# A change to a kernel

A Trainium2 kernel in raw Bass. Each change is traced through the code before it is run; then its result is given, and at the end why.

## The inputs

The reference program's inputs, by name, type and shape:

~~~text
L0_attn_a_x: float32 [2, 1024, 128]
L0_attn_a_time_maa_x: float32 [1, 1, 128]
L0_attn_a_time_maa_w: float32 [1, 1, 128]
L0_attn_a_time_maa_k: float32 [1, 1, 128]
L0_attn_a_time_maa_v: float32 [1, 1, 128]
L0_attn_a_time_maa_r: float32 [1, 1, 128]
L0_attn_a_maa_w1: float32 [128, 128]
L0_attn_a_maa_w2: float32 [4, 32, 128]
L0_attn_a_decay_w1: float32 [128, 64]
L0_attn_a_decay_w2: float32 [64, 128]
L0_attn_a_time_decay: float32 [1, 1, 128]
L0_attn_a_time_faaaa: float32 [1, 16, 1, 1, 8]
L0_attn_a_Wr: float32 [128, 128]
L0_attn_a_Wk: float32 [128, 128]
L0_attn_a_Wv: float32 [128, 128]
L0_attn_a_Wo: float32 [128, 128]
L0_attn_a_ln_g: float32 [128]
L0_attn_a_ln_b: float32 [128]
L0_attn_b_w_qkv: float32 [3072, 128]
L0_attn_b_w_out: float32 [128, 1024]
L0_attn_b_b_out: float32 [128]
L0_ffn_gate_w: float32 [128, 32]
L0_ffn_shared_gate_w: float32 [128, 256]
L0_ffn_shared_up_w: float32 [128, 256]
L0_ffn_shared_down_w: float32 [256, 128]
L0_ffn_routed_gate_w: float32 [32, 128, 256]
L0_ffn_routed_up_w: float32 [32, 128, 256]
L0_ffn_routed_down_w: float32 [32, 256, 128]
~~~

## The kernel

This version passes the check below. Parts that the changes do not touch are left out, as marked.

~~~python
from contextlib import ExitStack
from dataclasses import dataclass
import concourse.bass as bass
from concourse import mybir
F32 = mybir.dt.float32
BF16 = mybir.dt.bfloat16
I32 = mybir.dt.int32
U32 = mybir.dt.uint32
ALU = mybir.AluOpType
ACT = mybir.ActivationFunctionType
AX = mybir.AxisListType.X
P = 128
C = 128
BATCH = 2
SEQ = 1024
TOK = BATCH * SEQ
TILES = TOK // P
CHUNK = 512
CT = CHUNK // P
STEPS = TOK // CHUNK
HALVES = SEQ // CHUNK
EPS = 1e-5
ARENA = 23808
BACK_AT = ARENA - TOK
HEADS_A = 16
N_A = C // HEADS_A
DECAY = 64
MIX = 32
HEADS_B = 16
D_B = 64
PAIRS = HEADS_B * D_B // P
LEVELS = 5
QK = 3 * CHUNK
TILES_B = QK // P
EXPERTS = 32
INNER = 256
WROW = 2 * INNER + INNER // P * C
SLOT_ROWS = 32
# ... lines 39 to 44 stand in the diff
TABLE = EXPERTS * HALF_TILES
WARM_FIRST, WARM_BETWEEN = 2, 1
assert SLOTS >= TOK // SLOT_ROWS + EXPERTS - 1 and RUNS % 8 == 0
CONST = {}
_at = 0
for _n, _w in [("ident", P), ("half", TILES), ("head_ones", P), ("later", P), ("expert_rank", EXPERTS),
               ("tile_reset", EXPERTS * TILES), ("slot_no", SLOTS), ("tile_start", TILES),
               ("mask_causal", 32), ("mask_block", 32), ("pick", N_A * P)]:
    CONST[_n] = (_at, _w)
    _at += _w
CONST_COLS = _at
class Chain:
    def __init__(self, eng, sem):
        self.eng, self.sem, self.n, self.moving = eng, sem, 0, 0
    def __call__(self, ins):
        ins.then_inc(self.sem, 1)
        self.n += 1
        self.eng.wait_ge(self.sem, self.moving + self.n)
    def enter(self, i, per):
        self.moving, self.start, self.per = i * per, self.n, per
    def leave(self, times):
        assert self.n - self.start == self.per, (self.n - self.start, self.per)
        self.moving, self.n = 0, self.start + self.per * times
def hybrid_block(nc, w, out):
    with ExitStack() as ctx:
        def sb(name, shape, dt=F32):
            return ctx.enter_context(nc.sbuf_tensor(name, shape, dt))
        def sem(name):
            return ctx.enter_context(nc.semaphore(name))
        psum = ctx.enter_context(nc.psum_tensor("psum", [P, 8 * 512], F32))
        bank = [psum[:, i * 512:i * 512 + 512] for i in range(8)]
        experts = sb("experts", [P, EXPERTS * WROW])
        x_tok = sb("x_tok", [P, TOK])
        const = sb("const", [P, CONST["pick"][0]])
        vectors = sb("vectors", [P, 9])
        gate_w = sb("gate_w", [P, EXPERTS])
        shared_up = sb("shared_up", [P, 2 * INNER])
        shared_down = sb("shared_down", [P, INNER // P * C])
        zeros = sb("zeros", [P, C])
        place_col = sb("place_col", [P, 2])
        spare = sb("spare", [P, RUNS])
        exact_bf = sb("exact_bf", [P, 2 * P], BF16)
        ones_bf, later_bf = exact_bf[:, 0:P], exact_bf[:, P:2 * P]
        attend_bf = sb("attend_bf", [P, 2 * P], BF16)
        mask_bf, pair_bf = attend_bf[:, 0:P], attend_bf[:, P:2 * P]
        masks = sem("masks")
        stat = sb("stat", [P, 4 * CT])
        arena = sb("arena", [P, ARENA])
        used = [0]
        def carve(n):
            at = used[0]
            used[0] += n
            assert used[0] <= ARENA, used[0]
            return arena[:, at:at + n]
        def constant(name):
            at, width = CONST[name]
            return const[:, at:at + width]
        ident = constant("ident")
        (maa_x, maa_w, maa_k, maa_v, maa_r, t_decay, faaaa, ln_g, ln_b) = (vectors[:, i:i + 1] for i in range(9))
        sorted_x = [nc.dram_tensor(f"sorted_x{k}", (RUNS * P, ROW), F32, kind="Internal").ap() for k in range(2)]
        y_tok = nc.dram_tensor("y_tok", (TOK + RUNS * P, C), F32, kind="Internal").ap()
        loaded, loaded_later, loaded_turned = sem("loaded"), sem("loaded_later"), sem("loaded_turned")
        loaded_x, loaded_experts = [sem(f"loaded_x{c}") for c in range(STEPS)], sem("loaded_experts")
        loaded_weights = sem("loaded_weights")
        ids = sem("ids")
        zero_row, zeroed, stored = sem("zero_row"), sem("zeroed"), sem("stored")
        dve_chain, act_chain, pool_chain = sem("dve_chain"), sem("act_chain"), sem("pool_chain")
        ln_var, ln_rstd = sem("ln_var"), sem("ln_rstd")
        def tiles_of(ap):
            return ap.rearrange("p (a b) -> p a b", b=C)
        def over(col):
            return col.unsqueeze(2).to_broadcast([P, CT, C])
        mean, var, rstd = (stat[:, CT * i:CT * i + CT] for i in range(3))
        def norm_first(dve, chain, src, centred, square):
            chain(dve.reduce_sum(mean, src, AX))
            chain(dve.scalar_tensor_tensor(tiles_of(centred), over(mean), -1.0 / C, src, ALU.mult, ALU.add))
            chain(dve.tensor_tensor(square, centred, centred, ALU.mult))
            chain(dve.reduce_sum(var, tiles_of(square), AX))
            dve.tensor_scalar(var, var, 1.0 / C, EPS, ALU.mult, ALU.add).then_inc(ln_var, 1)
        def norm_last(dve, centred, target, n):
# ... lines 125 to 144 left out
        a_bn, a_stats = carve(CT * 6), [[carve(2 * CT) for _ in range(STEPS)] for _ in range(2)]
        a_rstd, a_shift = ([[carve(CT) for _ in range(STEPS)] for _ in range(2)] for _ in range(2))
        a_xn, a_yn = carve(CHUNK), carve(CHUNK)
        F_ROWS_AT, F_SMALL_AT = used[0], ARENA - 400
        a_x = [carve(CHUNK + 1) for _ in range(2)]
        a_xx, a_mix, a_th = carve(CHUNK), carve(CHUNK), carve(CHUNK)
        a_t = [carve(CHUNK) for _ in range(4)]
        F_ROWS_END = used[0]
        a_d = carve(CHUNK)
        a_k, a_v, a_r = ([carve(CHUNK) for _ in range(2)] for _ in range(3))
        TABLES_AT = used[0]
        a_kv = [carve(CHUNK) for _ in range(4)]
        TABLES_END = used[0]
        a_g = [carve(CHUNK) for _ in range(4)]
        a_state = carve(N_A * (CHUNK + 1)).rearrange("p (m t) -> p m t", m=N_A)
        a_ruk, a_diag, a_y, a_ynt = (carve(CHUNK) for _ in range(4))
        assert used[0] <= F_SMALL_AT, used[0]
        s = {n: sem("a_" + n) for n in (
            "heads weights mixers turned_v spread rows_in rows decay_in decay_mean decay_exp var rstd shift var_y rstd_y shift_y xn xt xs xx "
# ... lines 164 to 173 left out
        def a_pe(pe):
# ... lines 175 to 220 left out
            def spread_rows(c, q):
                if q == 0:
                    pe.wait_ge(s["rows"], 1)
# ... lines 224 to 229 left out
                for j in range(HALF):
                    if q == 0 and j == HALF - 1:
                        pe.wait_ge(s["mix"], min(c + 2, STEPS))
                    rows = slice(32 * j, 32 * j + 32)
                    i = pe.matmul(WIDE[j][:, :], a_rows[rows, q * P:q * P + P], a_v[c % 2][rows, :], start=True, stop=True)
# ... lines 235 to 272 left out
            def warm(columns, times=1):
                for _ in range(times):
# ... lines 275 to 299 left out
            def keep_busy(c, n):
                after(pe, s["y"], c)
                for _ in range(n):
                    pe.matmul(YB[:, :], ident, wrkvo, start=True, stop=True)
            def keep_busy_last(n):
                pe.wait_ge(s["kv"], N_A * STEPS)
                for _ in range(n):
# ... lines 307 to 370 left out
        def a_act(act):
# ... lines 372 to 457 left out
            def heads_and_rows():
# ... lines 459 to 461 left out
                act.activation(a_rows, DECAYS[:, 0:2 * P], ACT.Copy).then_inc(s["rows"], 1)
            def masks_in():
                act.wait_ge(loaded_later, LATER_LOADS * 16)
                act.wait_ge(masks, 1)
                for n, name in enumerate(("mask_causal", "mask_block")):
                    for j in range(4):
                        rows, at = slice(32 * j, 32 * j + 32), 64 * n + j % 2 * 32
                        act.activation(mask_bf[rows, at:at + 32], constant(name)[rows, :], ACT.Copy)
# ... lines 470 to 613 left out
        def a_dve(dve):
# ... lines 615 to 669 left out
            def own_rows():
# ... lines 671 to 675 left out
                chain(dve.tensor_scalar(spare[:, :], constant("slot_no")[:, 0:RUNS], float(P), float(TOK), ALU.mult, ALU.add))
# ... lines 677 to 743 left out
        f_gated = [carve(CHUNK) for _ in range(2)]
        f_h = [carve(CHUNK) for _ in range(2)]
        f_slot_col, f_slot_row = carve(1), carve(SLOTS)
# ... lines 747 to 766 left out
        f_picks = [carve(TABLE) for _ in range(2)] + [carve(HALF_TILES)]
# ... lines 768 to 773 left out
        f_slot_at, f_row = sb("slot_at", [P, SLOTS], I32), sb("row", [P, TILES], U32)
        f_to = sb("to", [P, RUNS], U32)
        f_gx = [carve(ROW) for _ in range(8)]
        f_gxt = [carve(P) for _ in range(2)]
        f_sg, f_sh = ([a[:, i * INNER:i * INNER + INNER] for i in range(2)] for a in f_gated)
        f_sht = [f_h[0][:, i * INNER:i * INNER + INNER] for i in range(2)]
        f_gy = [carve(C) for _ in range(4)]
        f_w = [carve(WROW) for _ in range(6)]
        f_w_act, f_w_dve = ([carve(WROW) for _ in range(5)] for _ in range(2))
        assert used[0] <= F_SMALL_AT, used[0]
        EARLY, EARLY_TILES, EARLY_AT = 2, 2 * CT, used[0] - WROW
# ... lines 785 to 795 left out
        f_bn, f_stats = carve(CT * 6), [carve(2 * CT) for _ in range(STEPS)]
        f_rstd, f_shift = ([carve(CT) for _ in range(STEPS)] for _ in range(2))
# ... lines 798 to 800 left out
        signals = ("ids shift xn xn_last xt xt_copied logits best scored scaled counts placed slot_col slot_row rows shared gated h y_shared down "
                   "gx_t gxt gu sg sh sh_t sht y y_copied to w_act w_dve").split()
        t = {n: sem("f_" + n) for n in signals}
        PER = {n: RUNS for n in signals}
        PER.update({n: STEPS for n in "shift xn xt xt_copied logits best scaled y_shared down".split()})
        PER.update(shift=STEPS - 1, xn=STEPS - 1)
        PER.update({n: 2 for n in "ids counts placed".split()})
        PER.update(scored=3)
        PER.update({n: 1 for n in "xn_last slot_col slot_row rows".split()})
        PER.update(shared=4 * STEPS, gated=2 * STEPS, h=2 * STEPS)
# ... lines 811 to 816 left out
        def rows_bank(k, c):
            if k == 0:
                return bank[(2, 1, 1, 0)[c]]
            return ring("rows", c, 0) if c < EARLY else bank[c % 2]
        def logits_bank(k, c, chunks=1):
            if k == 1 and c < EARLY:
                return ring("logits", c, 0)[:, 0:CT * EXPERTS]
            at = c % 2 * CT * EXPERTS if k == 1 else 0
            return (bank[0] if k == 1 else rows_bank(k, c))[:, at:at + chunks * CT * EXPERTS]
# ... lines 826 to 868 left out
        def route(dve, chain, k, c, chunks, between=lambda: None):
# ... lines 870 to 888 left out
            at = c % 2 * CT
            dve.tensor_tensor(one_hot_of(c // 2).rearrange("p (e i) -> p i e", e=EXPERTS)[:, at:at + chunks * CT, :],
# ... lines 891 to 906 left out
        def front_scale(pool, k, c):
            front_done(pool, k, "xt", c + 1)
            front_done(pool, k, "scored", 2 if c < EARLY else 3)
            rows = rows_of(k, c)
            pool.tensor_tensor(rows, rows, part_of(f_score, c).unsqueeze(2).to_broadcast([P, CT, C]), ALU.mult)\
# ... lines 912 to 955 left out
            before, a = half_of(k, 0), half_of(k, 1)
            front_done(dve, k, "counts", 2)
            start = by(a.counts)[:, :, 0]
            chain(dve.tensor_tensor(start, start, before.over, ALU.add))
            chain(dve.tensor_tensor_scan(a.upto, tile_reset, a.counts, 0.0, ALU.mult, ALU.add))
            whole_slots(dve, chain, a)
            chain(dve.tensor_tensor_scan(a.taken, a.slots, zeros[:, 0:EXPERTS], before.taken[:, EXPERTS - 1:EXPERTS],
                                         ALU.add, ALU.add))
            chain(dve.tensor_tensor(a.first, a.taken, a.slots, ALU.subtract))
            chain(dve.tensor_tensor(a.jump, a.first, before.taken, ALU.subtract))
            chain(dve.tensor_tensor(a.place, a.upto, a.rank, ALU.add))
            chain(dve.scalar_tensor_tensor(by(a.upto), by(a.place), 0.0, spread(a.jump), ALU.is_ge, ALU.mult))
            chain(dve.tensor_tensor(a.place, a.place, a.upto, ALU.add))
            chain(dve.tensor_tensor(by(a.place), by(a.place), spread(before.taken), ALU.add))
            row_numbers(dve, chain, a, 1)
            chain(dve.tensor_scalar(before.cmp[:, 0:EXPERTS], before.taken, place_col[:, 1:2], None, ALU.is_le))
            chain(dve.reduce_sum(before.cmp[:, EXPERTS:], before.cmp[:, 0:EXPERTS], AX))
            chain(dve.scalar_tensor_tensor(before.cmp[:, EXPERTS:], before.cmp[:, EXPERTS - 1:EXPERTS], -float(EXPERTS), before.cmp[:, EXPERTS:],
                                           ALU.mult, ALU.add))
            chain(dve.tensor_scalar(before.cmp[:, 0:EXPERTS], a.taken, place_col[:, 1:2], None, ALU.is_le))
            chain(dve.reduce_sum(f_slot_col, before.cmp, AX))
            dve.tensor_scalar(f_slot_col, f_slot_col, EXPERTS - 1.0, None, ALU.min).then_inc(t["slot_col"], 1)
        LATE = (1, 1)
        def shared_in(pe, k, c):
            front_done(pe, k, "h", 2 * c)
            for n in (0, 2, 1, 3):
                pe.matmul(bank[2 + n][:, :], shared_up[:, n * P:n * P + P], turned_rows(k, c),
                          start=True, stop=True).then_inc(t["shared"], 1)
        def shared_out(pe, k, c):
            front_done(pe, k, "h", 2 * c + 2)
            front_done(pe, k, "down", c)
            front_done(pe, k, "placed", 1)
            for i in range(CT):
                for half in range(2):
                    mm = pe.matmul(bank[6][:, i * C:i * C + C], f_h[half][:, i * P:i * P + P],
                                   shared_down[:, half * C:half * C + C], start=(half == 0), stop=(half == 1))
            mm.then_inc(t["y_shared"], 1)
        def gate_shared(act, k, c, n):
            front_done(act, k, "shared", 4 * c + 2 * n + 1)
            front_done(act, k, "h", 2 * (c - 1) + n + 1)
            act.activation(f_gated[n], bank[2 + n][:, :], ACT.Silu).then_inc(t["gated"], 1)
        def product_shared(dve, k, c):
            front_done(dve, k, "y_shared", c)
            for n in range(2):
                front_done(dve, k, "shared", 4 * c + 2 * n + 2)
                front_done(dve, k, "gated", 2 * c + n + 1)
                dve.tensor_tensor(f_h[n], f_gated[n], bank[4 + n][:, :], ALU.mult).then_inc(t["h"], 1)
        def add_shared(dve, k, c):
            chunk = x_tok[:, c * CHUNK:c * CHUNK + CHUNK]
            front_done(dve, k, "y_shared", c + 1)
            dve.tensor_tensor(chunk, chunk, bank[6][:, :], ALU.add).then_inc(t["down"], 1)
        def f_pe(pe, k):
            def done(eng, name, count):
                if count > 0:
                    eng.wait_ge(t[name], PER[name] * k + count)
            late = LATE[k]
            if k == 0:
                front_logits(pe, k, 2)
                for _ in range(4):
                    pe.matmul(rows_bank(k, 3)[:, :], ident, shared_up[:, :], start=True, stop=True)
                front_turn(pe, k, 3)
                front_logits(pe, k, 3)
                shared_out(pe, k, 0)
            else:
                front_turn(pe, k, 2)
                front_turn(pe, k, 3)
                front_logits(pe, k, 2)
                front_logits(pe, k, 3)
                shared_out(pe, k, 0)
            count_tokens(pe, k, 1)
            shared_in(pe, k, late)
            done(pe, "slot_col", 1)
            pe.matmul(bank[7][0:1, 0:P], f_slot_col, ident, start=True, stop=True).then_inc(t["slot_row"], 1)
            shared_out(pe, k, late)
            for c in range(late + 1, STEPS):
                shared_in(pe, k, c)
                shared_out(pe, k, c)
            done(pe, "placed", 2)
            done(pe, "down", STEPS)
            done(pe, "rows", 1)
# ... lines 1036 to 1042 stand in the diff
            def turn_in(s):
                pe.wait_ge(slot_in[s % 8], 16 * (RUNS // 8 * k + s // 8 + 1))
# ... lines 1045 to 1052 stand in the diff
                    mm = pe.matmul(bank[2 + s % 2][rows, :], f_gxt[s % 2][:, rows], weights, start=True, stop=True)
                mm.then_inc(t["gu"], 1)
            def turn_h(s):
                done(pe, "sh", s + 1)
                for half in range(2):
                    part = slice(half * P, half * P + P)
                    mm = pe.transpose(bank[4 + s % 2][:, part], f_sh[s % 2][:, part], ident)
# ... lines 1060 to 1066 stand in the diff
                        mm = pe.matmul(bank[6 + s % 2][SLOT_ROWS * j:SLOT_ROWS * j + SLOT_ROWS, 0:C], f_sht[s % 2][:, rows],
# ... lines 1068 to 1077 stand in the diff
                    down(s - 2)
                if 0 <= s - 1 < RUNS:
                    turn_h(s - 1)
        def f_act(act, k):
            def done(eng, name, count):
                if count > 0:
                    eng.wait_ge(t[name], PER[name] * k + count)
            if k == 0:
                front_copy(act, k, 3)
            else:
                gate_shared(act, k, 0, 0)
                front_norm(act, k, 2)
                gate_shared(act, k, 0, 1)
                front_copy(act, k, 2)
                front_copy(act, k, 3)
            front_score(act, k, 1)
            for c in range(LATE[k], STEPS):
                for n in range(2):
                    gate_shared(act, k, c, n)
            def copy_in(s):
                done(act, "gx_t", s + 1)
                done(act, "gu", s - 1)
                act.activation(f_gxt[s % 2], bank[s % 2][:, 0:P], ACT.Copy).then_inc(t["gxt"], 1)
            def gate(s):
                done(act, "gu", s + 1)
                done(act, "sh", s - 1)
                act.activation(f_sg[s % 2], bank[2 + s % 2][:, 0:INNER], ACT.Silu).then_inc(t["sg"], 1)
            def copy_y(s):
                done(act, "y", s + 1)
                after(act, returned[s % 4], 16 * (RUNS // 4 * k + s // 4))
# ... lines 1108 to 1114 stand in the diff
            for s in range(2):
                copy_weights(s)
            for s in range(-1, RUNS + 2):
                if s + 1 < RUNS:
                    copy_in(s + 1)
                if 0 <= s and s + 2 < RUNS:
                    copy_weights(s + 2)
                if 0 <= s < RUNS:
                    gate(s)
                if 0 <= s - 2:
                    copy_y(s - 2)
        def f_dve(dve, chain, k):
            def done(eng, name, count):
                if count > 0:
                    eng.wait_ge(t[name], PER[name] * k + count)
            if k == 0:
                front_statistics(dve, chain, 3)
                first_rows(dve, chain, k)
            else:
                row_ids(dve, k)
                first_rows(dve, chain, k)
            c = STEPS - 1
            dve.wait_ge(ln_rstd, LN_F[k] + STEPS)
            for i in range(CT):
                ins = dve.tensor_scalar(rows_of(k, c)[:, i], x_tok[:, c * CHUNK + i * C:c * CHUNK + i * C + C],
                                        f_stats[c][:, 2 * i:2 * i + 1], f_rstd[c][:, i:i + 1], ALU.subtract, ALU.mult)
            ins.then_inc(t["xn_last"], 1)
            if k == 1:
                product_shared(dve, k, 0)
                route(dve, chain, k, 2, 2)
            else:
                route(dve, chain, k, 2, 1)
                product_shared(dve, k, 0)
                route(dve, chain, k, 3, 1)
            late = LATE[k]
            add_shared(dve, k, late - 1)
            second_places(dve, chain, k)
# ... lines 1152 to 1158 stand in the diff
                    product_shared(dve, k, c + 1)
            def product(s):
                done(dve, "sg", s + 1)
                done(dve, "sh_t", s - 1)
                dve.tensor_tensor(f_sh[s % 2], f_sg[s % 2], bank[2 + s % 2][:, INNER:2 * INNER], ALU.mult)\
                   .then_inc(t["sh"], 1)
            def copy_h(s):
                done(dve, "sh_t", s + 1)
                done(dve, "y", s - 1)
# ... lines 1168 to 1186 stand in the diff
            part = slice(c * CHUNK, c * CHUNK + CHUNK)
            return dve.tensor_tensor(x_tok[:, part], x_tok[:, part], f_back[:, part], ALU.add)
        def scatter(pool, k, tiles):
            last = tiles[-1] // HALF_TILES
            front_done(pool, k, "scaled", 2 * last + 2)
            front_done(pool, k, "ids", last + 1)
            front_done(pool, k, "placed", last + 1)
            pool.wait_ge(zeroed, 64)
            for i in tiles:
                pool.indirect_dma_start(out=sorted_x[k], out_offset=bass.IndirectOffsetOnAxis(ap=f_row[:, i:i + 1], axis=0),
                                        in_=row_of(k, i), in_offset=None).then_inc(scattered, 16)
        def f_pool(pool, k):
            def done(eng, name, count):
                if count > 0:
                    eng.wait_ge(t[name], PER[name] * k + count)
            if k == 0:
                front_scale(pool, k, 0)
                front_scale(pool, k, 1)
                front_power(pool, k, 3)
                scatter(pool, k, range(0, HALF_TILES))
            else:
                front_power(pool, k, 2)
                front_power(pool, k, 3)
                scatter(pool, k, range(0, HALF_TILES))
            front_scale(pool, k, 2)
            front_scale(pool, k, 3)
            scatter(pool, k, range(HALF_TILES, TILES))
            def address(s):
                pool.wait_ge(slot_in[s % 8], 16 * (RUNS // 8 * k + s // 8 + 1))
                pool.tensor_copy(f_to[:, s:s + 1], f_gx[s % 8][:, C:ROW]).then_inc(t["to"], 1)
            for s in range(2):
                address(s)
            for s in range(RUNS):
                if s + 2 < RUNS:
                    address(s + 2)
                done(pool, "to", s + 1)
                done(pool, "y_copied", s + 1)
                pool.indirect_dma_start(out=y_tok, out_offset=bass.IndirectOffsetOnAxis(ap=f_to[:, s:s + 1], axis=0),
                                        in_=f_gy[s % 4], in_offset=None).then_inc(returned[s % 4], 16)
        def f_sp(sp, k):
            def done(eng, name, count):
                if count > 0:
# ... lines 1229 to 1235 stand in the diff
                done(sp, "to", s - 7)
                sp.dma_start(f_gx[s % 8], sorted_x[k][s * P:s * P + P, :]).then_inc(slot_in[s % 8], 16)
            done(sp, "rows", 1)
            for s in range(6):
                if s % 2 == 0:
                    done(sp, "down", s // 2)
                weights(s)
            sp.wait_ge(scattered, 16 * TILES * (k + 1))
            for s in range(8):
                fetch(s)
            for s in range(6, RUNS):
                if s + 2 < RUNS:
                    fetch(s + 2)
                weights(s)
            for j in range(4):
                sp.wait_ge(returned[j], 16 * (RUNS // 4) * (k + 1))
            for c in range(STEPS):
                sp.dma_start(tiles_of(f_back[:, c * CHUNK:c * CHUNK + CHUNK]),
                             y_tok[c * CHUNK:c * CHUNK + CHUNK].rearrange("(i p) c -> p i c", p=P)).then_inc(gathered[c], 16)
        used[0] = 0
        b_x = carve(TOK)
        b_odd, b_even = carve(TOK // 2), carve(TOK // 2)
        b_q, b_k = carve(QK), carve(QK)
        b_v = [carve(TILES_B * P).rearrange("p (i d) -> p i d", d=P) for _ in range(2)]
        b_s = carve(QK)
        b_max = carve(2 * TILES_B)
        b_e = [carve(QK) for _ in range(2)]
        b_y, b_zt, b_rec, b_yn = carve(SEQ), carve(SEQ), carve(SEQ), carve(SEQ)
        b_rz = carve(SEQ // 32)
        b_w, b_wo = [carve(3 * P) for _ in range(2)], [carve(C) for _ in range(2)]
        b_bias = carve(C)
        b_ones = carve(D_B)
        b_bn, b_stats = carve(CT * 6), [carve(2 * CT) for _ in range(STEPS)]
        b_rstd, b_shift = ([carve(CT) for _ in range(STEPS)] for _ in range(2))
        assert used[0] <= EARLY_AT, (used[0], EARLY_AT)
        b_low = arena[:, used[0]:EARLY_AT]
        b_picks = [b_low[:, TABLE:TABLE + CT * EXPERTS], b_low[:, TABLE + CT * EXPERTS:2 * TABLE], b_low[:, 2 * TABLE:2 * TABLE + CT]]
        f_half_early = Half(place=b_low[:, TABLE:2 * TABLE], counts=b_low[:, 0:TABLE], rank=b_low[:, TABLE:2 * TABLE],
                            **f_early_half)
        b_norm = [b_y[:, 0:CHUNK], b_y[:, CHUNK:SEQ]] + [carve(CHUNK) for _ in range(2)]
        assert used[0] <= BACK_AT, used[0]
        b_warm = carve(1)
        coarse_of = [[b_rec[:, 0:SEQ // 2], b_yn], [carve(SEQ // 2), carve(SEQ // 2)]]
        assert used[0] <= F_SMALL_AT, used[0]
        b_pool = [[], []]
        for b in range(BATCH):
            at = 0
            for level in range(1, LEVELS + 1):
                width = SEQ // 2 ** level
                b_pool[b].append(coarse_of[b][0] if level == 1 else coarse_of[b][1][:, at:at + width])
                at += 0 if level == 1 else width
        h = {n: sem("b_" + n) for n in (
            "shift xn xt x pooled packed packed_odd ready coarse proj drained scored subbed turned expd weighed merged summed y_out z_out divided normed o biased "
            "acc logits_in").split()}
        w_in, wo_in, bias_in = [sem(f"b_w_in{r}") for r in range(2)], [sem(f"b_wo_in{r}") for r in range(2)], sem("b_bias_in")
        UNITS = BATCH * PAIRS
        IN, IN_Y = 8, (2, 3)
        MERGES = LEVELS
        LAST = UNITS - 1
        AMONG = {PAIRS + 3: [("rows", 0, 0)], PAIRS + 4: [("rows", 1, 0), ("logits", 0, 0)], PAIRS + 5: [("logits", 1, 0)],
                 PAIRS + 6: [("place", 0, 0)]}
        filled = []
        for n in range(-1, UNITS + 1):
            if n + 1 < UNITS:
                filled += [("in", n + 1, j) for j in range(IN) if j not in IN_Y]
            filled += AMONG.get(n, [])
            if n in (2, 3):
                filled += [("turn", n, 0)]
            if 1 <= n < UNITS:
                filled += [("out", n - 1, j) for j in range(2)]
        turn_of = {f: i for i, f in enumerate(filled)}
        def ring(kind, n, j):
            if kind == "out" and n == LAST:
                n = LAST - 1
            if kind == "in" and j in IN_Y:
                return Y[j - IN_Y[0]]
            return bank[turn_of[kind, n, j] % 2]
        S, Y, Z = bank[2:4], bank[4:6], bank[6:8]
        def turned_in(c):
            return Z[c] if c < 2 else ring("turn", c, 0)
# ... lines 1316 to 1368 left out
        def b_pe(pe):
# ... lines 1370 to 1376 left out
            def keep_busy(times):
                for _ in range(times):
                    pe.matmul(Y[0], ident, const[:, 0:CHUNK], start=True, stop=True)
            def bank_free(kind, n, j):
# ... lines 1381 to 1385 left out
                if before >= 0:
# ... lines 1387 to 1391 left out
                    elif kind == "rows":
# ... lines 1393 to 1407 left out
            def project_last(n):
                at = n // PAIRS * CHUNK + 3 * P
                bank_free("in", n, 4)
                for which, x in enumerate((b_odd, b_even)):
                    mm = pe.matmul(ring("in", n, 4)[:, which * P:which * P + P], b_w[n % 2][:, which * P:which * P + P],
                                   x[:, at:at + P], start=True, stop=True)
                mm.then_inc(h["proj"], 1)
            def values(n):
# ... lines 1416 to 1425 left out
            def scores(n, part):
# ... lines 1427 to 1432 left out
                for head in range(2):
                    rows = slice(head * D_B, head * D_B + D_B)
                    mask = mask_bf[rows, rough * 64:rough * 64 + 64].unsqueeze(1).to_broadcast([D_B, count, 64])
                    pe.matmul(S[head][:, 0:64 * count], pair_bf[rows, :], mask, start=True, stop=False)
                for i in range(part.start, part.stop):
                    for r in range(2):
                        for head in range(2):
                            rows = slice(head * D_B, head * D_B + D_B)
                            at = (i - part.start) * 64
                            mm = pe.matmul(S[head][64 * r:64 * r + 64, at:at + 64], qk_block(b_q, i, r)[rows],
                                           qk_block(b_k, i, r)[rows], start=False, stop=(i == part.stop - 1))
                mm.then_inc(h["scored"], 1)
            def sum_weights(n, part):
                e = chunk_of(b_e[n % 2], part)
                after(pe, h["z_out"], n)
                for i in range(part.start, part.stop):
                    for head in range(2):
                        for r in range(2):
                            rows, out = slice(64 * r, 64 * r + 64), slice(64 * head, 64 * head + 64)
                            for cols, place in places(r, i):
                                mm = pe.matmul(place(Z[r][out]), b_ones[rows], e[rows, head, i - part.start, cols],
# ... lines 1454 to 1456 left out
            def weighted(n, part):
# ... lines 1458 to 1465 left out
                for i in range(part.start, part.stop):
                    for head in range(2):
                        for r in range(2):
                            rows, out = slice(64 * r, 64 * r + 64), slice(64 * head, 64 * head + 64)
                            for cols, place in places(r, i):
                                mm = pe.matmul(place(Y[r][out]), b_v[n % 2][rows, i, out], e[rows, head, i - part.start, cols],
                                               start=(i == 0), stop=last_place(r, i, cols))
                mm.then_inc(h["weighed"], 1)
            def add_weights(n):
                pe.wait_ge(h["merged"], MERGES * n + MERGES)
                after(pe, h["z_out"], n)
                for head in range(2):
                    for r in range(2):
                        rows, out = slice(64 * r, 64 * r + 64), slice(64 * head, 64 * head + 64)
                        mm = pe.matmul(Z[r][out], b_ones[rows], b_e[n % 2][rows, head * CHUNK:head * CHUNK + CHUNK],
# ... lines 1481 to 1507 left out
            values(0)
            for n in range(UNITS + 1):
# ... lines 1510 to 1525 left out
                if new:
                    values(n + 1)
                for kind, c, j in AMONG.get(n, []):
                    bank_free(kind, c, j)
                    if kind == "rows":
# ... lines 1531 to 1554 left out
        def b_act(act):
# ... lines 1556 to 1617 left out
            for n in range(UNITS + 1):
# ... lines 1619 to 1633 left out
                for kind, c, j in AMONG.get(n, []):
                    if kind == "rows":
# ... lines 1636 to 1648 left out
        def b_dve(dve, chain):
# ... lines 1650 to 1705 left out
            def gather_out(n, j):
                dve.wait_ge(h["biased"], n // PAIRS + 1)
                dve.wait_ge(h["o"], 2 * n + j + 1)
                at = n // PAIRS * SEQ + j * CHUNK
                part = slice(at, at + CHUNK)
# ... lines 1711 to 1856 left out
        def b_sp(sp):
            def weights_in(n):
                sp.dma_start(b_w[n % 2].rearrange("p (n c) -> p n c", c=P), w["w_qkv"][n % PAIRS])\
                  .then_inc(w_in[n % 2], 16)
            def out_weights_in(n):
                sp.dma_start(b_wo[n % 2], w["w_out"][n % PAIRS]).then_inc(wo_in[n % 2], 16)
            sp.dma_start(b_bias, w["b_out"].to_broadcast([P, C])).then_inc(bias_in, 16)
# ... lines 1864 to 1866 left out
            for n in range(2, UNITS + 1):
                if n < UNITS:
                    sp.wait_ge(h["proj"], IN * (n - 2) + IN)
                    weights_in(n)
                if n >= 3:
                    sp.wait_ge(h["o"], 2 * (n - 3) + 2)
# ... lines 1873 to 1883 left out
        for m in range(N_A):
            rows = slice(32 * (m % 4) + 16 * (m // 4), 32 * (m % 4) + 16 * (m // 4) + HEADS_A)
            turned_loads.append((wo_turned[rows, :], w["wrkvo"][:, 3 * C:4 * C].rearrange("(h m) c -> m h c", m=N_A)[m]))
            turned_loads.append((ln_turned[rows, :], w["vectors"][:, 7:9].rearrange("(h m) c -> m h c", m=N_A)[m]))
# ... lines 1888 to 1891 left out
        def _(sp):
            def x_in(c):
                sp.dma_start(tiles_of(x_tok[:, c * CHUNK:c * CHUNK + CHUNK]),
                             w["x"][c * CT:c * CT + CT].rearrange("i p c -> p i c")).then_inc(loaded_x[c], 16)
            x_in(0)
            for dst, src in loads:
                sp.dma_start(dst, src).then_inc(loaded, 16)
            for dst, src in weight_loads:
                sp.dma_start(dst, src).then_inc(loaded_weights, 16)
            for c in range(1, STEPS):
                x_in(c)
            for dst, src in later:
                sp.dma_start(dst, src).then_inc(loaded_later, 16)
            for dst, src in turned_loads:
                sp.dma_start(dst, src).then_inc(loaded_turned, 16)
            for i in range(EXPERT_LOADS):
                part = slice(i * EXPERTS * WROW // EXPERT_LOADS, (i + 1) * EXPERTS * WROW // EXPERT_LOADS)
                sp.dma_start(experts[:, part], w["experts"][:, part]).then_inc(loaded_experts, 16)
            sp.wait_ge(zero_row, 1)
            sp.wait_ge(ids, 2)
            for k in range(2):
                empty = sorted_x[k].rearrange("(s p) c -> p s c", p=P)
                sp.dma_start(empty[:, :, 0:C], zeros[:, :].unsqueeze(1).to_broadcast([P, RUNS, C])).then_inc(zeroed, 16)
                sp.wait_ge(zeroed, 32 * k + 16)
                sp.dma_start(empty[:, :, C], spare[:, :], allow_slow_non_contiguous=True).then_inc(zeroed, 16)
            f_sp(sp, 0)
            b_sp(sp)
            f_sp(sp, 1)
            for c in range(STEPS):
                sp.wait_ge(final, c + 1)
                sp.dma_start(out[c * CT:c * CT + CT].rearrange("i p c -> p i c"),
                             tiles_of(x_tok[:, c * CHUNK:c * CHUNK + CHUNK])).then_inc(stored, 16)
            sp.wait_ge(stored, 16 * STEPS)
        @block.tensor
        def _(pe):
# ... lines 1927 to 1931 left out
        def _(act):
# ... lines 1933 to 1937 left out
        def _(pool):
# ... lines 1939 to 1945 left out
        def _(dve):
# ... lines 1947 to 1952 left out
def _constants():
    import numpy as np
    c = np.zeros((P, CONST_COLS), np.float32)
    def put(name, value):
        at, width = CONST[name]
        c[:, at:at + width] = np.broadcast_to(value, (P, width))
# ... lines 1959 to 1975 left out
def kernel(**inputs):
# ... lines 1977 to 1982 left out
    laid = {
# ... lines 1984 to 2002 left out
        ], 2).reshape(P, EXPERTS * WROW),
# ... lines 2004 to 2014 left out
~~~

## The check

Each version is built for the chip and then run in the instruction-level simulator with its race detector on. The run must end, and the outputs must be finite and agree with the reference within bounds. A version can fail by a data race, a semaphore race, a deadlock, NaN or inf, wrong values, a read of memory that it has not written, or a refusal by the build. The simulator fills memory that was never written with NaN and refuses most reads of bytes that still belong to an earlier tile.

## Change 1, to the kernel above

~~~diff
--- before.py
+++ after.py
@@ -39,6 +39,7 @@
 SLOTS = 96
 SIDE = P // SLOT_ROWS
 RUNS = SLOTS * SLOT_ROWS // P
+FOUND = 4
 ROW = C + 1
 ROUNDER = 1.5 * 2.0 ** 28
 HALF_TILES = TILES // 2
@@ -1036,7 +1037,9 @@
             pe.wait_ge(loaded_experts, 16 * EXPERT_LOADS)
             expert_at = {}
             def find(s):
-                expert_at[s] = pe.value_load(f_slot_at[0:1, SIDE * s:SIDE * s + 1], min_val=0, max_val=(EXPERTS - 1) * WROW)
+                _, values = nc.values_load_multi_w_load_instructions(
+                    f_slot_at[0:1, s:s + FOUND], [pe.engine], min_val=0, max_val=(EXPERTS - 1) * WROW)
+                expert_at.update(zip(range(s, s + FOUND), values))
             def side_weights(s, at, n):
                 return (experts[:, bass.ds(expert_at[s] + at, n)], f_w_act[s % 5][:, at:at + n],
                         f_w_dve[s % 5][:, at:at + n], f_w[s % 6][:, at:at + n])
@@ -1045,8 +1048,10 @@
                 pe.transpose(bank[s % 2][:, 0:P], f_gx[s % 8][:, 0:C], ident).then_inc(t["gx_t"], 1)
             def gate_up(s):
                 done(pe, "gxt", s + 1)
-                done(pe, "w_act", s + 1)
-                done(pe, "w_dve", s + 1)
+                if s < 2:
+                    done(pe, "w_act", s + 1)
+                if s < 3:
+                    done(pe, "w_dve", s + 1)
                 pe.wait_ge(w_slot[s % 6], 16 * (RUNS // 6 * k + s // 6 + 1))
                 for j, weights in enumerate(side_weights(s, 0, 2 * INNER)):
                     rows = slice(SLOT_ROWS * j, SLOT_ROWS * j + SLOT_ROWS)
@@ -1060,7 +1065,6 @@
                 mm.then_inc(t["sh_t"], 1)
             def down(s):
                 done(pe, "sht", s + 1)
-                done(pe, "y_copied", s - 1)
                 for half in range(2):
                     for j, weights in enumerate(side_weights(s, 2 * INNER + half * C, C)):
                         rows = slice(half * P + SLOT_ROWS * j, half * P + SLOT_ROWS * j + SLOT_ROWS)
@@ -1068,10 +1072,10 @@
                                        weights, start=(half == 0), stop=(half == 1))
                 mm.then_inc(t["y"], 1)
             for s in range(-1, RUNS + 2):
-                if 0 <= s < RUNS:
-                    find(s)
                 if s + 1 < RUNS:
                     turn_in(s + 1)
+                if 0 <= s < RUNS and s % FOUND == 0:
+                    find(s)
                 if 0 <= s < RUNS:
                     gate_up(s)
                 if 0 <= s - 2:
@@ -1108,7 +1112,7 @@
                 act.activation(f_gy[s % 4], bank[6 + s % 2][:, 0:C], ACT.Copy).then_inc(t["y_copied"], 1)
             def copy_weights(s):
                 done(act, "y", s - 4)
-                at = act.value_load(f_slot_at[0:1, SIDE * s + 1:SIDE * s + 2], min_val=0, max_val=(EXPERTS - 1) * WROW)
+                at = act.value_load(f_slot_at[0:1, 1 * RUNS + s:1 * RUNS + s + 1], min_val=0, max_val=(EXPERTS - 1) * WROW)
                 act.activation(f_w_act[s % 5], experts[:, bass.ds(at, WROW)], ACT.Copy).then_inc(t["w_act"], 1)
             done(act, "rows", 1)
             act.wait_ge(loaded_experts, 16 * EXPERT_LOADS)
@@ -1152,7 +1156,7 @@
             product_shared(dve, k, late)
             done(dve, "slot_row", 1)
             chain(dve.tensor_scalar(f_slot_row[0:1, :], bank[7][0:1, 0:SLOTS], float(WROW), None, ALU.mult))
-            dve.tensor_copy(f_slot_at[0:1, :], f_slot_row[0:1, :]).then_inc(t["rows"], 1)
+            dve.tensor_copy(f_slot_at[0:1, :].rearrange("o (j s) -> o s j", j=SIDE), f_slot_row[0:1, :].rearrange("o (s j) -> o s j", j=SIDE)).then_inc(t["rows"], 1)
             for c in range(late, STEPS):
                 add_shared(dve, k, c)
                 if c + 1 < STEPS:
@@ -1168,19 +1172,19 @@
                 dve.tensor_copy(f_sht[s % 2], bank[4 + s % 2][:, 0:INNER]).then_inc(t["sht"], 1)
             def copy_weights(s):
                 done(dve, "y", s - 4)
-                at = dve.value_load(f_slot_at[0:1, SIDE * s + 2:SIDE * s + 3], min_val=0, max_val=(EXPERTS - 1) * WROW)
+                at = dve.value_load(f_slot_at[0:1, 2 * RUNS + s:2 * RUNS + s + 1], min_val=0, max_val=(EXPERTS - 1) * WROW)
                 dve.tensor_copy(f_w_dve[s % 5], experts[:, bass.ds(at, WROW)]).then_inc(t["w_dve"], 1)
             done(dve, "rows", 1)
             dve.wait_ge(loaded_experts, 16 * EXPERT_LOADS)
-            for s in range(2):
+            for s in range(3):
                 copy_weights(s)
             for s in range(0, RUNS + 1):
                 if s >= 1:
                     copy_h(s - 1)
                 if s < RUNS:
                     product(s)
-                if s + 2 < RUNS:
-                    copy_weights(s + 2)
+                if s + 3 < RUNS:
+                    copy_weights(s + 3)
             done(dve, "down", STEPS)
         def add_experts(dve, k, c):
             dve.wait_ge(gathered[c], 16 * (k + 1))
@@ -1229,7 +1233,7 @@
                     eng.wait_ge(t[name], PER[name] * k + count)
             def weights(s):
                 done(sp, "y", s - 5)
-                at = sp.value_load(f_slot_at[0:1, SIDE * s + 3:SIDE * s + 4], min_val=0, max_val=(EXPERTS - 1) * WROW)
+                at = sp.value_load(f_slot_at[0:1, 3 * RUNS + s:3 * RUNS + s + 1], min_val=0, max_val=(EXPERTS - 1) * WROW)
                 sp.dma_start(f_w[s % 6], w["experts"][:, bass.ds(at, WROW)]).then_inc(w_slot[s % 6], 16)
             def fetch(s):
                 done(sp, "gx_t", s - 7)
~~~

### Trace

**1. The hunks in order.**
- `FOUND = 4` is a new constant.
- PE `find` loads four slot offsets at once from `f_slot_at[0:1, s:s + FOUND]`.
- `gate_up` keeps its `w_act` wait only for s < 2 and its `w_dve` wait only for s < 3.
- `down` loses `done(pe, "y_copied", s - 1)`. The memory concerned is `bank[6 + s % 2]`.
- In the PE loop `find` moves behind `turn_in` and runs every fourth trip.
- ACT, DVE and SP read `f_slot_at` at `j * RUNS + s`.
- The DVE writer of `f_slot_at` transposes (s, j) to (j, s).
- DVE preloads three weight slots instead of two and then runs three ahead.

**2. The layout of `f_slot_at`.** SLOTS = 96, SIDE = 4, RUNS = 96·32/128 = 24. The writer views its output as `"o (j s) -> o s j"` and its input as `"o (s j) -> o s j"`, both 1×24×4. Input element 4s+j therefore lands at 24j+s. PE reads s..s+3 (j = 0), ACT reads 24+s, DVE 48+s, SP 72+s, and the last is 72+23 = 95. All 96 elements are written, and every reader still stands behind `rows`: PE, ACT, DVE and SP each call `done(..., "rows", 1)`. Indices and bounds agree.

**3. Does each `expert_at[s]` exist before use?** `find(0)` runs in trip 0 before `gate_up(0)` and fills 0..3. Trip 4 fills 4..7, and trip 20 fills 20..23. `down(2)` in trip 4 and `down(3)` in trip 5 use values of the earlier group, after `find(4)`. Those values must sit in registers that the second load does not reuse. The dictionary holds separate values, as it did before; how the builder places the registers is not printed, so this stays a small open risk.

**4. Is `w_act` still covered for s ≥ 2?** ACT trip s−2 issues `copy_weights(s)`, and trip s−1 issues `copy_in(s)`, which increments `gxt`. `gate_up(s)` waits for `gxt` ≥ s+1. For s = 2: `copy_weights(2)` in trip 0, `copy_in(2)` in trip 1. For s = 23: trips 21 and 22. The Trainium skill gives ScalarE a strict FIFO, so the weights copy is ahead of the signal; the read on PE is then ordered as far as same-engine completion order carries. Slots 0 and 1 keep their explicit wait, since `copy_in(0)` and `copy_in(1)` run with only the two preloads before them.

**5. Is `w_dve` covered for s ≥ 3?** DVE trip s−3 issues `copy_weights(s)`, and `product(s-2)` follows in trip s−2. PE trip s−1 ran `turn_h(s-2)`, which waits `sh` ≥ s−1, before trip s runs `gate_up(s)`. At s = 3: `copy_weights(3)` ends DVE trip 0, `product(1)` stands in trip 1, and `turn_h(1)` in PE trip 2. At s = 23 the chain is `copy_weights(23)` in trip 20, `product(21)`, `turn_h(21)` in PE trip 22. It holds in each trip.

**6. Can the third preload overwrite or deadlock?** `copy_weights(s + 3)` writes slot (s+3)%5, last read by `down(s-2)`, and waits `y` ≥ s−1, which is exactly that. At s = 10: slot 3, held by run 8, with `y` ≥ 9. `down(8)` needs `sht` ≥ 9, from `copy_h(8)` in DVE trip 9, already issued. So there is no cycle. `copy_weights(2)` now writes `f_w_dve[2]` behind `rows`, rather than behind `product(0)`. Uses of other names aliasing that arena range stand in left-out lines; the printed carving shows `EARLY_AT` at `f_w_dve[4]`, not at slot 2. Not decided further here.

**7. Does anything replace the removed `y_copied` wait in the steady state?** `down(s)` writes `bank[6 + s % 2][:, 0:C]`, which ACT `copy_y(s-2)` reads. `copy_y(s-2)` closes ACT trip s. `copy_in(s+2)` opens ACT trip s+1. PE trip s+2 runs `gate_up(s+2)`, waiting `gxt` ≥ s+3, and only then `down(s)`. For s = 10: `copy_y(8)` in ACT trip 10, `copy_in(12)` in trip 11, `gate_up(12)` before `down(10)`. Ordered. At s = 21: `copy_y(19)` in trip 21, `copy_in(23)` in trip 22, `gate_up(23)` before `down(21)`. Ordered as well.

**8. And in the tail, s = 22?** PE trip 24 has no `gate_up`, because of `if 0 <= s < RUNS`. The last `gxt` wait PE makes is for 24, met by `copy_in(23)` at the start of ACT trip 22. `copy_y(20)` stands at the end of that same trip, after `gate(22)`. So `gxt` says nothing about it.

The remaining wait is `sht` ≥ 23. Follow it back: `copy_h(22)` waits `sh_t` ≥ 23, which is `turn_h(22)`; that waits `sh` ≥ 23, `product(22)`; that waits `sg` ≥ 23, `gate(22)`. `gate(22)` precedes `copy_y(20)` on ACT, so it is no evidence either. `copy_h(22)` also waits `y` ≥ 21, which is only that `down(20)` wrote the bank, not that ACT read it.

**9. Could another semaphore give the order?** `y_copied` is otherwise waited for by Pool before its scatter into `y_tok`, which raises `returned`. In the run loop up to `down(22)` PE waits on `slot_in`, `gxt`, `w_slot`, `sh`, `sht`, and in the first runs on `w_act` and `w_dve`, and none of these waits depends on `copy_y(20)`: `fetch` waits on `to` and `gx_t`, and `weights` on `y`. Further, `copy_y(20)` can be held by `after(act, returned[s % 4], 16 * (RUNS // 4 * k + s // 4))`, that is `returned[0]` ≥ 16·5 for k = 0, a DMA completion, while the `sht` path goes on through DVE.

So `down(22)` on PE may write `bank[6]` while ACT still reads run 20's result from it.

**10. s = 23 likewise.** `down(23)` waits `sht` ≥ 24, back through `turn_h(23)`, `product(23)` and `gate(23)`. `copy_y(21)` follows `gate(23)` in ACT trip 23. `bank[7]` is unordered in the same way. Both happen for k = 0 and k = 1. The Trainium skill's PSUM page says a TensorE write and a ScalarE read of one bank and quadrant must be kept apart by semaphore, since the hardware does not arbitrate.

**11. Weighing.** The layout change, the index changes and the thinned weight waits close. Register placement and the early `f_w_dve[2]` write rest on unseen lines. The removed `y_copied` wait is covered up to run 21 and uncovered for runs 22 and 23, where no printed path orders the ACT read before the PE write. A race detector that judges by ordering should report it at the end of the first expert pass, k = 0. The forecast is a data race on PSUM banks 6 and 7; the pass remains possible only if the detector looks at actual overlap in time.

Verdict before the run: it fails with a data race (chance of passing: 14 in 100).

### Result

The version failed with a data race.

~~~text
PsumBankConflict: PSUM bank conflict (core 0): PE WRITE(psum) and the earlier Activation READ(psum) both use PSUM bank 6, partitions 0-31, and nothing orders them: the earlier instruction is Activation instruction #222 and engine PE is only synchronized with Activation instructions through #221.
Prior Instruction I-7264 : ACT Activation wait:S[f_returned0]>=80 out=[dt.float32@arena_set+8819:[[23808, 128], [1, 128]]] in=[dt.float32@psum_set+3072:[[4096, 128], [1, 128]], 0, 1, 0] func=ActivationFunctionType.Copy  update:S[f_y_copied]++1
Current Instruction I-2466 :  PE Matmult out=[dt.float32@psum_set+3072:[[4096, 32], [1, 128]]] in=[dt.float32@experts_set:R[PE_tmp_2464][[24576, 128], [1, 128]], dt.float32@arena_set+1024:[[23808, 128], [1, 32]]] start_tensor_calc=True stop_tensor_calc=False tile_size=(128, 32) tile_position=(0, 0) 
~~~

## Trying a fix

Step 8 found it: the ACT read waiting for `f_returned0` >= 80 is `copy_y(20)`, ACT #222, while PE is synchronized through #221 when `down(22)` writes bank 6. Step 10 gives bank 7's twin. Both tail runs need their `y_copied` wait back.

~~~diff
--- before.py
+++ after.py
@@ -1066,4 +1066,6 @@
             def down(s):
                 done(pe, "sht", s + 1)
+                if s >= RUNS - 2:
+                    done(pe, "y_copied", s - 1)
                 for half in range(2):
                     for j, weights in enumerate(side_weights(s, 2 * INNER + half * C, C)):
~~~

`down(22)` and `down(23)` now wait for 21 and 22 copies, offset by `PER` in the second pass, so both reads precede the writes. Those copies need `down(20)`, `down(21)` and earlier returns, and on ACT they stand behind `gate(22)` and `gate(23)`, whose `gate_up(22)` and `gate_up(23)` PE issues before `down(22)`, so no cycle arises. Earlier runs keep the `gxt` order and met no report. The second pass remains unseen: its early write of `f_w_dve[2]` covers attention weights, whose reads appear ordered before `slot_row`. That leaves a modest risk. Chance of passing: 88 in 100.

The patched version passed the check.

The run confirms that the wait for `s >= RUNS - 2` ends the report, and that both passes run clean in the check; the patched version was not run on a chip. It cures the fault by restoring the order for two of the 24 runs of each pass. It takes back the removal of the wait for those two runs only. The other hunks passed together; none was tested alone.

## Why change 1 failed

The rule that decides the case is that a TensorE write and a ScalarE read of one PSUM bank and quadrant need an order; it comes from the message and the Trainium skill's PSUM page. Before the change `done(pe, "y_copied", s - 1)` gave that order in every run from s = 2 on; for s = 0 and s = 1 it waits for nothing. By that page a chip can be harmed too: an overlap raises `PSUM_COLLISION` and the colliding reads mostly return wrong data. A late copy could take run 22's sums for run 20's. Not run on a chip.

The trace in hindsight. Steps 8 and 9 decided it, and they hold: the missing `gate_up` at s = 22 leaves `copy_y(20)` unordered. The reason that step 4 gives for the kept `w_act` waits is wrong: the two ACT preloads are the copies for runs 0 and 1, and they stand ahead of `copy_in(0)`, so `gxt` covers those runs as well.

Step 10's `bank[7]` pair, and the second pass k = 1, were not reported, because the run stopped first; the restored wait covers both. Step 3 (register placement) and step 6 (what aliases the early `f_w_dve[2]` write) left points open. That the reads of what `f_w_dve[2]` covers come before `slot_row`, as the fix assumed, rests on left-out lines. The patched version passes with both kept, so neither fails this check; the chip is not settled by that.

To carry over. When a wait is removed from a software-pipelined loop because another stage's wait implies it, check each trip in which that other stage does not run, such as the last ones here, and trace whether the remaining waits reach past the read being protected.
